# A change to a kernel

A Trainium2 kernel in Tile for eight cores. Each change is traced through the code before it is run; then its result is given, and at the end why.

## The inputs

From the reference program:

~~~python
kernel_name = 'mk_seq_postln_d1_jaxref_r8_bc137d'
~~~

The reference program's inputs, by name, type and shape, before any split over the cores:

~~~text
L0_attn_x: bfloat16 [4, 1024, 128]
L0_attn_W_in: bfloat16 [384, 128]
L0_attn_W_out: bfloat16 [128, 192]
L0_attn_conv_w: bfloat16 [192, 1, 3]
L0_attn_conv_b: bfloat16 [192]
L0_attn_dt_w: bfloat16 [192, 192]
L0_attn_dt_b: bfloat16 [192]
L0_attn_A: bfloat16 [192]
L0_attn_Dp: bfloat16 [192]
L0_ffn_gate_w: bfloat16 [8, 128]
L0_ffn_w1: bfloat16 [8, 128, 128]
L0_ffn_b1: bfloat16 [8, 128]
L0_ffn_w2: bfloat16 [8, 128, 128]
L0_ffn_b2: bfloat16 [8, 128]
L0_ffn_w3: bfloat16 [8, 128, 128]
L0_ffn_b3: bfloat16 [8, 128]
L0_ffn_sw1: bfloat16 [128, 128]
L0_ffn_sb1: bfloat16 [128]
L0_ffn_sw2: bfloat16 [128, 128]
L0_ffn_sb2: bfloat16 [128]
L0_ffn_sw3: bfloat16 [128, 128]
L0_ffn_sb3: bfloat16 [128]
~~~

## The kernel

This version passes the check below.

~~~python
import concourse.tile as tile
from concourse import mybir, bass
from concourse.libnrt import PhysicalAddress, get_fabric, logical_to_physical_core_id
BF = mybir.dt.bfloat16
F32 = mybir.dt.float32
ET = mybir.EngineType
OP = mybir.AluOpType
AF = mybir.ActivationFunctionType
AX = mybir.AxisListType
NARM = 128
def input_shard_spec():
    return {}
def _pa(arm, r):
    base = arm.logical - arm.logical % 8
    return PhysicalAddress.from_phys(
        logical_to_physical_core_id(base + r, arm.node_id_4), node_id=arm.node_id_4
    )
def _mask(a, b):
    return get_fabric().get_dma_mask(a.rid, int(a.se_id), b.rid, int(b.se_id))
def _first(m, n):
    return sum(1 << i for i in [i for i in range(16) if m >> i & 1][:n])
def kernel(tc, ins, outs):
    nc = tc.nc
    out = outs[0]
    I = {k.replace("L0_attn_", "").replace("L0_ffn_", ""): v for k, v in ins.items()}
    xf = I["x"][:, :, :].rearrange("b l d -> (b l) d")
    of = out[:, :, :].rearrange("b l d -> (b l) d")
    act = nc.scalar.activation
    mm = nc.tensor.matmul
    V = nc.vector
    G = nc.gpsimd
    def vec192(ap):
        return ap[:].rearrange("(j p) -> p j", p=96)
    with tc.tile_pool(name="sb", bufs=1) as sb, tc.tile_pool(name="wk", bufs=4) as wk, \
            tc.psum_pool(name="ps", bufs=1) as ps, \
            tc.manual_schedule(engines={ET.PE, ET.Activation, ET.DVE, ET.Pool, ET.SP}):
        nth = [0]
        def psum(tag, dt=F32, cols=512):
            if tag == "h3":
                nth[0] += 1
                tag = "h3" + "abc"[nth[0] % 3]
            return ps.tile([128, cols], dt, name="ps_" + tag, tag=tag, bufs=2 if tag in ("h1", "y") else 1)
        def T(shape, name, dt=BF):
            return sb.tile(shape, dt, name=name)
        xin = T([128, 2, 2, 128], "xin")
        xh = T([2, 128], "xh")
        allo = T([128, 8, 4, 128], "allo")
        car = T([96, 2, 2], "car", F32)
        carr = T([96, 2, 2], "carr", F32)
        cars = T([96, 2], "cars", F32)
        win = T([96, 4, 128], "win")
        cwb = T([128, 192, 3], "cwb")
        dtw = T([96, 2, 192], "dtw")
        wo = T([128, 192], "wo")
        vecs = T([96, 4, 2], "vecs")
        vf = T([96, 4, 2], "vf", F32)
        bcol = T([128, 2, 9], "bcol")
        ge = T([8, 128], "ge")
        gec = T([8, 128], "gec")
        gw = T([128, 8], "gw")
        b2 = T([128, 128], "b2")
        w1 = T([128, 9, 128], "w1")
        w3 = T([128, 9, 128], "w3")
        w2r = T([128, 9, 128], "w2r")
        w2 = T([128, 9, 128], "w2")
        w2m = T([128, 9], "w2m", F32)
        b2r = T([128, 128], "b2r")
        b2m = T([128, 1], "b2m", F32)
        ident = T([128, 128], "ident")
        cen = T([128, 128], "cen")
        zz = T([128, 512], "zz")
        ct = T([128, 512], "ct")
        eps = T([128, 1], "eps", F32)
        def dummies(n, dep=None):
            p = psum("cb")
            for _ in range(n):
                mm(p[:], lhsT=zz[:, 0:128] if dep is None else dep, rhs=zz[:], start=True, stop=True)
        V.memset(xh[:], 0.0)
        G.dma_start(out=cwb[:], in_=I["conv_w"][:, :, :].rearrange("(a e) o k -> a (e o) k", a=1).to_broadcast([128, 192, 3]))
        for arm in tc.SwitchCoreId([ET.SP], n=NARM):
            r = arm.logical % 8
            nc.sync.dma_start(out=xin[:], in_=xf[r * 512:(r + 1) * 512, :].rearrange("(h p s) d -> p h s d", h=2, s=2))
            row = (r + 1) * 512 if r % 2 == 0 else r * 512 - 1
            dst = 1 if r % 2 == 0 else 0
            nc.sync.dma_start(out=xh[dst:dst + 1, :], in_=xf[row:row + 1, :])
        winr = I["W_in"][:, :].rearrange("(j p) d -> p j d", p=96)
        nc.scalar.preload_act_table(AF.Silu)
        nc.scalar.dma_start(out=win[:, 2:4, :], in_=winr[:, 2:4, :])
        nc.scalar.dma_start(out=win[:, 0:2, :], in_=winr[:, 0:2, :])
        V.memset(zz[:], 0.0)
        V.memset(ident[:], 1.0)
        dummies(4)
        G.affine_select(out=ident[:], in_=ident[:], compare_op=OP.is_equal, fill=0.0, base=0,
                        pattern=[[-1, 128]], channel_multiplier=1)
        for i, nm in enumerate(["conv_b", "dt_b", "A", "Dp"]):
            G.dma_start(out=vecs[:, i, :], in_=vec192(I[nm]))
        conv_b, dt_b = vecs[:, 0, :], vecs[:, 1, :]
        Aw, Dp = vf[:, 2, :], vf[:, 3, :]
        nc.sync.dma_start(out=dtw[:], in_=I["dt_w"][:, :].rearrange("(j p) c -> p j c", p=96))
        nc.sync.dma_start(out=wo[:], in_=I["W_out"][:, :])
        nc.sync.dma_start(out=ge[:], in_=I["gate_w"][:, :])
        V.memset(carr[:], 0.0)
        V.memset(eps[:], 1e-5)
        V.memset(b2r[:], 0.0)
        V.memset(ct[:], 1.0)
        wT = T([128, 4, 192], "wT")
        xT = T([128, 514], "xT")
        px = [psum(tag, BF, 1024) for tag in ("h3", "y")]
        for t in range(4):
            nc.tensor.transpose(px[t // 2][:, t % 2 * 128:(t % 2 + 1) * 128], xin[:, t // 2, t % 2, :], ident[:])
        pz = psum("h1", BF, 1024)
        for i in range(2, 4):
            nc.tensor.transpose(pz[:, (i - 2) * 96:(i - 1) * 96], win[:, i, :], ident[:96, :96])
        dummies(1)
        pw = psum("h3", BF, 1024)
        for i in range(2):
            nc.tensor.transpose(pw[:, i * 96:(i + 1) * 96], win[:, i, :], ident[:96, :96])
        nc.tensor.transpose(pw[:, 192:194], xh[:], ident[:2, :2])
        for h, copy in ((0, nc.scalar.copy), (1, nc.vector.tensor_copy)):
            copy(xT[:, 1 + 256 * h:257 + 256 * h].rearrange("d (p s) -> d s p", s=2),
                 px[h][:, 0:256].rearrange("d (s p) -> d s p", s=2))
        V.tensor_copy(out=wT[:, 3, :], in_=pz[:, 0:192])
        for k in (1, 0, 2):
            V.tensor_tensor(out=wT[:, k, :], in0=pw[:, 0:192], in1=cwb[:, :, k], op=OP.mult)
            if k == 1:
                for i in range(2):
                    V.tensor_copy(out=xT[:, 513 * i:513 * i + 1], in_=pw[:, 192 + i:193 + i])
        V.tensor_scalar(out=cen[:], in0=ident[:], scalar1=-1.0 / 128, scalar2=None, op0=OP.add)
        xc = T([96, 2, 512], "xc")
        sz = T([96, 2, 512], "sz")
        dt = T([96, 2, 512], "dt")
        ae = T([96, 2, 512], "ae")
        u = T([96, 2, 512], "u")
        w = T([96, 2, 512], "w")
        cs = T([96, 2, 512], "cs")
        q = T([96, 2, 512], "q")
        y1 = T([96, 2, 512], "y1")
        pp = T([96, 2, 512], "pp")
        dwT = T([96, 2, 192], "dwT")
        woT = T([96, 2, 136], "woT")
        woD = T([96, 2, 136], "woD")
        woC = T([96, 2, 136], "woC")
        for j in range(2):
            p = psum("h3")
            mm(p[:96, :], lhsT=wT[:, 3, j * 96:(j + 1) * 96], rhs=xT[:, 1:513], start=True, stop=True)
            act(sz[:, j, :], p[:96, :], AF.Silu)
        for j in range(2):
            p = psum("h1")
            for k in (1, 0, 2):
                mm(p[:96, :], lhsT=wT[:, k, j * 96:(j + 1) * 96], rhs=xT[:, k:k + 512], start=(k == 1), stop=(k == 2))
            act(xc[:, j, :], p[:96, :], AF.Silu, bias=conv_b[:, j:j + 1])
        pd = psum("cb", BF, 1024)
        for cj in range(2):
            for ej in range(2):
                nc.tensor.transpose(pd[:96, cj * 192 + ej * 96:cj * 192 + (ej + 1) * 96],
                                    dtw[:, ej, cj * 96:(cj + 1) * 96], ident[:96, :96])
        po = psum("y")
        for cj in range(2):
            mm(po[:96, cj * 128:(cj + 1) * 128], lhsT=wo[:, cj * 96:(cj + 1) * 96], rhs=cen[:], start=True, stop=True)
        V.tensor_copy(out=dwT[:], in_=pd[:96, 0:384])
        V.tensor_copy(out=woT[:, :, 0:128], in_=po[:96, 0:256].rearrange("p (j d) -> p j d", j=2))
        V.tensor_copy(out=vf[:], in_=vecs[:])
        gst, gmv = T([8, 6], "gst", F32), T([8, 2], "gmv", F32)
        V.bn_stats(out=gst[:], in_=ge[:])
        V.bn_aggr(out=gmv[:], in_=gst[:])
        V.tensor_scalar(out=gec[:], in0=ge[:], scalar1=gmv[:, 0:1], scalar2=None, op0=OP.subtract)
        for j in range(2):
            p = psum("h1")
            for c in range(2):
                mm(p[:96, :], lhsT=dwT[:, c, j * 96:(j + 1) * 96], rhs=xc[:, c, :], start=(c == 0), stop=(c == 1))
            act(dt[:, j, :], p[:96, :], AF.Softplus, bias=dt_b[:, j:j + 1])
        nc.scalar.preload_act_table_set("natural_log_exp_and_others")
        pg = psum("y", BF, 1024)
        nc.tensor.transpose(pg[:, 0:8], gec[:], ident[:8, :8])
        V.tensor_copy(out=gw[:], in_=pg[:, 0:8])
        pg = psum("h3")
        for j in range(2):
            mm(pg[:96, j * 8:(j + 1) * 8], lhsT=wo[:, j * 96:(j + 1) * 96], rhs=gw[:], start=True, stop=True)
        V.tensor_copy(out=woT[:, :, 128:136], in_=pg[:96, 0:16].rearrange("p (j e) -> p j e", j=2))
        for t, nm in ((w2r, "w2"), (w1, "w1"), (w3, "w3")):
            nc.sync.dma_start(out=t[:, 8, :], in_=I["s" + nm][:, :])
            nc.sync.dma_start(out=t[:, 0:8, :], in_=I[nm][:, :, :].rearrange("e d f -> d e f"))
            if t is w2r:
                G.dma_start(out=b2r[0:8, :], in_=I["b2"][:, :])
                G.dma_start(out=b2r[8:9, :], in_=I["sb2"][:].rearrange("(o f) -> o f", o=1))
        for i, (a, s) in enumerate([("b1", "sb1"), ("b3", "sb3")]):
            G.dma_start(out=bcol[:, i, 0:8], in_=I[a][:, :].rearrange("e f -> f e"))
            G.dma_start(out=bcol[:, i, 8:9], in_=I[s][:].rearrange("(f o) -> f o", o=1))
        cc_cm = tc.collective(replica_groups=[list(range(8))], shared_outs=[carr[:], allo[:]], sems=5)
        cc = cc_cm.__enter__()
        rs = cc.sems[0]
        H = [slice(0, 256), slice(256, 512)]
        for j in range(2):
            G.tensor_tensor(out=pp[:, j, :], in0=xc[:, j, :], in1=sz[:, j, :], op=OP.mult)
            V.tensor_scalar(out=woD[:, j, :], in0=woT[:, j, :], scalar1=Dp[:, j:j + 1], scalar2=None, op0=OP.mult)
        vs = [psum(tag)[:, 0:128] for tag in ("y", "h3", "y", "h3")]
        lg = [psum("h1"), psum("h3")]
        def vo(t):
            return vs[t]
        def lgt(t):
            return lg[t // 2][:, t % 2 * 8:(t % 2 + 1) * 8]
        def out_proj(t, ch, wgt, stop=False):
            for j in range(2):
                mm(vo(t), lhsT=ch[:, j, tok(t)], rhs=wgt[:, j, 0:128], start=False, stop=stop and j == 1)
            for j in range(2):
                mm(lgt(t), lhsT=ch[:, j, tok(t)], rhs=wgt[:, j, 128:136], start=False, stop=stop and j == 1 and t % 2 == 1)
        def tok(t, lo=0):
            return slice(lo + 256 * (t // 2) + t % 2, lo + 256 * (t // 2) + 256, 2)
        for t in range(4):
            mm(vo(t), lhsT=xT[:, tok(t, 1)], rhs=cen[:], start=True, stop=False)
            mm(lgt(t), lhsT=xT[:, tok(t, 1)], rhs=gw[:], start=(t % 2 == 0), stop=False)
        dummies(13)
        for t in range(4):
            out_proj(t, pp, woD)
        dummies(3)
        for j in range(2):
            act(ae[:, j, :], dt[:, j, :], AF.Exp, scale=Aw[:, j:j + 1])
            V.tensor_tensor(out=u[:, j, :], in0=xc[:, j, :], in1=dt[:, j, :], op=OP.mult)
        V.reduce_sum(out=w2m[:], in_=w2r[:], axis=AX.X)
        V.tensor_scalar(out=w2m[:], in0=w2m[:], scalar1=-1.0 / 128, scalar2=None, op0=OP.mult)
        def center(e):
            act(w2[:, e, :], w2r[:, e, :], AF.Identity, bias=w2m[:, e:e + 1])
        for e in range(5):
            center(e)
        for j in range(2):
            for h in range(2):
                V.scalar_tensor_tensor(out=w[:, j, H[h]], in0=u[:, j, H[h]], scalar=1.0, in1=ae[:, j, H[h]],
                                       op0=OP.mult, op1=OP.mult, accum_out=car[:, h, j:j + 1])
            G.tensor_tensor(out=q[:, j, H[0]], in0=ae[:, j, H[0]], in1=sz[:, j, H[0]], op=OP.mult)
        for arm in tc.SwitchCoreId([ET.Pool], n=NARM):
            r = arm.logical % 8
            if r % 2 == 0:
                pa = _pa(arm, r ^ 1)
                cc.remote_dma(carr[:], car[:], remote_sem=rs, pid=pa.pnc, routing_id=pa.rid,
                              dma_engine_mask=_first(_mask(arm.pa, pa), 1))
        for arm in tc.SwitchCoreId([ET.Pool], n=NARM):
            if arm.logical % 2:
                cc.wait_inc(rs, 1, acquire=[carr[:]])
        G.tensor_tensor(out=cars[:], in0=carr[:, 0, :], in1=carr[:, 1, :], op=OP.add)
        for j in range(2):
            G.tensor_tensor(out=q[:, j, H[1]], in0=ae[:, j, H[1]], in1=sz[:, j, H[1]], op=OP.mult)
        for j in range(2):
            act(woC[:, j, :], woT[:, j, :], AF.Copy, scale=cars[:, j:j + 1])
        for e in range(5, 9):
            G.tensor_scalar(out=w2[:, e, :], in0=w2r[:, e, :], scalar1=w2m[:, e:e + 1], scalar2=None, op0=OP.add)
        def scan(j, h):
            V.tensor_tensor_scan(out=cs[:, j, H[h]], data0=w[:, j, H[h]], data1=w[:, j, H[h]],
                                 initial=0.0 if h == 0 else car[:, 0, j:j + 1], op0=OP.add, op1=OP.bypass)
        def y1h(h):
            V.tensor_tensor(out=y1[:, :, H[h]], in0=cs[:, :, H[h]], in1=q[:, :, H[h]], op=OP.mult)
            for t in (2 * h, 2 * h + 1):
                out_proj(t, y1, woT, True)
        def carried(h):
            for t in (2 * h, 2 * h + 1):
                out_proj(t, q, woC)
        class LN:
            def __init__(self, src, dst, nm, rstd=None):
                self.src, self.dst = [p[:, 0:128] for p in src], dst
                self.st = T([128, 2, 6], nm + "st", F32)
                self.mv = T([128, 2, 2], nm + "mv", F32)
                self.lv = T([128, 2], nm + "lv", F32)
                self.rstd = T([128, 2], nm + "rs", F32) if rstd is None else rstd
            def stats(self, on_act=(1,)):
                for t in range(2):
                    if t in on_act:
                        act(junk[:], self.src[t], AF.Square, scale=128 ** -0.5, accum_out=self.mv[:, t, 1:2])
                    else:
                        V.bn_stats(out=self.st[:, t, :], in_=self.src[t])
                        V.bn_aggr(out=self.mv[:, t, :], in_=self.st[:, t, :])
            def scales(self):
                act(self.lv[:], self.mv[:, :, 1], AF.Ln, bias=eps[:])
                act(self.rstd[:], self.lv[:], AF.Exp, scale=-0.5)
            def norm2(self, on_act=(1,)):
                for t in range(2):
                    if t in on_act:
                        act(self.dst[:, t, :], self.src[t], AF.Copy, scale=self.rstd[:, t:t + 1])
                    else:
                        V.tensor_scalar(out=self.dst[:, t, :], in0=self.src[t], scalar1=self.rstd[:, t:t + 1], scalar2=None,
                                        op0=OP.mult)
        junk = T([128, 128], "junk")
        x1 = T([128, 4, 128], "x1")
        rs4 = T([128, 4], "rs4", F32)
        x1T = T([128, 512], "x1T")
        L1 = [LN(vs[2 * h:2 * h + 2], x1[:, 2 * h:2 * h + 2], "a%d" % h, rs4[:, 2 * h:2 * h + 2]) for h in range(2)]
        def x1t(h):
            pt = psum("h1", BF, 1024)
            for t in range(2):
                nc.tensor.transpose(pt[:, t * 128:(t + 1) * 128], x1[:, 2 * h + t, :], ident[:])
            return pt
        yo = T([128, 4, 128], "yo")
        def send():
            for arm in tc.SwitchCoreId([ET.Pool], n=NARM):
                r = arm.logical % 8
                pa = _pa(arm, 0)
                def m(s):
                    k = _mask(_pa(arm, s), pa)
                    return k
                for h in range(2):
                    sl = slice(2 * h, 2 * h + 2)
                    if r != 0:
                        cc.remote_dma(allo[:, r, sl], yo[:, sl], remote_sem=cc.sems[1 + 2 * h + (r > 3)],
                                      pid=pa.pnc, routing_id=pa.rid, dma_engine_mask=m(r))
                    else:
                        for i, (lo, hi) in enumerate(((1, 4), (4, 8))):
                            cc.wait_inc(cc.sems[1 + 2 * h + i], sum(bin(m(s)).count("1") for s in range(lo, hi)),
                                        acquire=[allo[:, lo:hi, sl]])
        ofr = of[:, :].rearrange("(r h p s) d -> p r h s d", p=128, h=2, s=2)
        def store():
            for arm in tc.SwitchCoreId([ET.SP], n=NARM):
                if arm.logical % 8 == 0:
                    own = of[0:512, :].rearrange("(h p s) d -> p h s d", h=2, s=2)
                    yor = yo[:].rearrange("p (h s) d -> p h s d", h=2)
                    for h in range(2):
                        nc.sync.dma_start(out=own[:, h], in_=yor[:, h])
                        for lo, hi in ((1, 4), (4, 8)):
                            nc.sync.dma_start(out=ofr[:, lo:hi, h], in_=allo[:, lo:hi, 2 * h:2 * h + 2])
        bc = [128, 2, 8]
        mx, dl, ex, mk, cf = (T([128, 4, 8], nm, F32) for nm in ("mx", "dl", "ex", "mk", "cf"))
        sm, rsm = T([128, 4], "sm", F32), T([128, 4], "rsm", F32)
        c16 = T([128, 4, 8], "c16")
        def top(h):
            rr = lg[h][:, 0:16].rearrange("p (t e) -> p t e", e=8)
            hs = slice(2 * h, 2 * h + 2)
            for t in range(2):
                V.max(out=mx[:, 2 * h + t, :], in_=rr[:, t, :])
            V.tensor_tensor(out=dl[:, hs], in0=rr, in1=mx[:, hs, 0:1].to_broadcast(bc), op=OP.subtract)
        def top2(h):
            rr = lg[h][:, 0:16].rearrange("p (t e) -> p t e", e=8)
            hs = slice(2 * h, 2 * h + 2)
            V.tensor_tensor(out=mk[:, hs], in0=rr, in1=mx[:, hs, 1:2].to_broadcast(bc), op=OP.is_ge)
        scan(0, 0)
        scan(1, 0)
        carried(0)
        y1h(0)
        L1[0].stats((0, 1))
        L1[0].scales()
        carried(1)
        dummies(4)
        scan(0, 1)
        scan(1, 1)
        L1[0].norm2((0, 1))
        y1h(1)
        pt = x1t(0)
        top(0)
        top2(0)
        L1[1].stats()
        V.tensor_copy(out=x1T[:, H[0]], in_=pt[:, 0:256])
        L1[1].scales()
        top(1)
        dummies(1)
        H3ACT = (7,)
        P, S, g, cbs = {}, {}, {}, {}
        def p1(e, sl=slice(0, 512), tag="h1"):
            P.setdefault(e, [None, None])
            if P[e][0] is None:
                P[e][0] = psum(tag)
            mm(P[e][0][:, sl], lhsT=w1[:, e, :], rhs=x1T[:, sl], start=True, stop=True)
        def p3(e, sl=slice(0, 512)):
            P.setdefault(e, [None, None])
            if P[e][1] is None:
                P[e][1] = psum("h3")
            mm(P[e][1][:, sl], lhsT=w3[:, e, :], rhs=x1T[:, sl], start=True, stop=True)
        p1(0, H[0], "y")
        p3(0, H[0])
        p1(1, H[0])
        V.tensor_tensor(out=dl[:], in0=dl[:], in1=rs4[:].unsqueeze(2).to_broadcast([128, 4, 8]), op=OP.mult)
        L1[1].norm2()
        act(ex[:], dl[:], AF.Exp)
        nc.scalar.preload_act_table(AF.Silu)
        dummies(1)
        pt = x1t(1)
        p3(1, H[0])
        p3(2, H[0])
        top2(1)
        V.reduce_sum(out=sm[:], in_=ex[:], axis=AX.X)
        V.tensor_tensor(out=cf[:], in0=ex[:], in1=mk[:], op=OP.mult)
        V.reciprocal(out=rsm[:], in_=sm[:])
        V.tensor_tensor(out=c16[:], in0=cf[:], in1=rsm[:].unsqueeze(2).to_broadcast([128, 4, 8]), op=OP.mult)
        V.tensor_copy(out=x1T[:, H[1]], in_=pt[:, 0:256])
        V.reduce_sum(out=b2m[:], in_=b2r[:], axis=AX.X)
        G.tensor_scalar(out=b2m[:], in0=b2m[:], scalar1=-1.0 / 128, scalar2=None, op0=OP.mult)
        G.tensor_scalar(out=b2[:], in0=b2r[:], scalar1=b2m[:], scalar2=None, op0=OP.add)
        ys = []
        def yt(t):
            return ys[t]
        def residual(t, tag):
            ys.append(psum(tag)[:, 0:128])
            mm(yt(t), lhsT=x1T[:, t * 128:(t + 1) * 128], rhs=ident[:], start=True, stop=False)
        def bias2(t):
            mm(yt(t), lhsT=ct[:, t * 128:(t + 1) * 128], rhs=b2[:], start=False, stop=False)
        def issue_silu(e):
            S[e] = wk.tile([128, 512], BF, name="s1", tag="s1")
            act(S[e][:], P[e][0][:], AF.Silu, bias=bcol[:, 0, e:e + 1])
        def h3_act(e):
            h3 = wk.tile([128, 512], BF, name="h3e", tag="h3e")
            act(h3[:], P[e][1][:], AF.Identity, bias=bcol[:, 1, e:e + 1])
            P[e] = [P[e][0], h3, P[e][1]]
        def glu(e, sl=slice(0, 512)):
            if e not in g:
                g[e] = wk.tile([128, 512], BF, name="g", tag="g", bufs=9)
            if e in H3ACT:
                V.tensor_tensor(out=g[e][:, sl], in0=P[e][1][:, sl], in1=S[e][:, sl], op=OP.mult)
            else:
                V.scalar_tensor_tensor(out=g[e][:, sl], in0=P[e][1][:, sl], scalar=bcol[:, 1, e:e + 1], in1=S[e][:, sl],
                                       op0=OP.add, op1=OP.mult)
        gc = {}
        def scale(e, eng, sl=slice(0, 512)):
            if e not in gc:
                gc[e] = wk.tile([128, 512], BF, name="gc", tag="gc", bufs=8)
            eng.tensor_tensor(out=gc[e][:, sl], in0=g[e][:, sl], in1=cbs[e][:, sl], op=OP.mult)
        def down(e, tiles=range(4), stop=False):
            for t in tiles:
                mm(yt(t), lhsT=gc.get(e, g[e])[:, t * 128:(t + 1) * 128], rhs=w2[:, e, :], start=False, stop=stop)
        half = [slice(0, 256), slice(256, 512)]
        pc = psum("cb", BF, 1024)
        cbd = T([128, 6, 512], "cbd")
        def bcast(e, dst):
            for t in range(4):
                nc.tensor.transpose(dst[:, t * 128:(t + 1) * 128], c16[:, t, e:e + 1].to_broadcast([128, 128]), ident[:])
        bk = psum("y", BF, 1024)
        bcast(0, bk)
        V.tensor_copy(out=cbd[:, 0, :], in_=bk[:, 0:512])
        p1(0, H[1])
        issue_silu(0)
        for t in range(4):
            nc.tensor.transpose(pc[:8, t * 128:(t + 1) * 128], c16[:, t, :], ident[:])
        V.tensor_copy(out=ct[0:8, :], in_=pc[:8, 0:512])
        for e in (1, 2, 3, 5, 4):
            nc.sync.dma_start(out=cbd[:, e, :], in_=ct[e:e + 1, :].unsqueeze(1).to_broadcast([1, 128, 512]))
        for e in range(6):
            cbs[e] = cbd[:, e, :]
        p1(1, H[1])
        issue_silu(1)
        p3(0, H[1])
        glu(0)
        scale(0, G)
        p1(2)
        issue_silu(2)
        p3(1, H[1])
        bk = psum("cb", BF, 1024)
        for e in (6, 7):
            cbs[e] = bk[:, (e - 6) * 512:(e - 5) * 512]
        bcast(6, cbs[6])
        residual(0, "y")
        bias2(0)
        glu(1)
        scale(1, G)
        p1(3)
        issue_silu(3)
        p3(2, H[1])
        bcast(7, cbs[7])
        glu(2)
        p1(4)
        issue_silu(4)
        p3(3)
        glu(3)
        p1(5)
        issue_silu(5)
        p3(4)
        glu(4)
        residual(1, "y")
        bias2(1)
        for h in range(2):
            for e in (2, 3, 4):
                scale(e, G, half[h])
        p1(6)
        issue_silu(6)
        p3(5)
        glu(5)
        p1(7)
        issue_silu(7)
        p3(6)
        glu(6)
        p1(8)
        issue_silu(8)
        p3(7)
        h3_act(7)
        down(0, (0, 1))
        p3(8)
        down(1, (0, 1))
        nc.scalar.preload_act_table_set("natural_log_exp_and_others")
        for t in (2, 3):
            residual(t, "h1")
            bias2(t)
        down(0, (2, 3))
        down(1, (2, 3))
        A, B = (0, 1), (2, 3)
        scale(5, V, half[0])
        scale(6, V, half[0])
        glu(8, half[0])
        glu(7, half[0])
        scale(5, V, half[1])
        scale(7, V, half[0])
        scale(6, V, half[1])
        down(2, A)
        down(5, A)
        down(3, A)
        down(6, A)
        for t in A:
            down(4, (t,))
            down(8, (t,))
            down(7, (t,), True)
        L2 = [LN([yt(2 * h), yt(2 * h + 1)], yo[:, 2 * h:2 * h + 2], "b%d" % h) for h in range(2)]
        L2[0].stats()
        L2[0].scales()
        glu(7, half[1])
        down(2, B)
        down(5, B)
        down(6, B)
        down(3, B)
        down(4, B)
        glu(8, half[1])
        scale(7, V, half[1])
        for t in B:
            down(8, (t,))
            down(7, (t,), True)
        L2[0].norm2()
        L2[1].stats()
        L2[1].scales()
        L2[1].norm2()
        send()
        store()
        cc_cm.__exit__(None, None, None)
~~~

## The check

Each version is built for the chip and then run in the instruction-level simulator with its race detector on. The run must end, and the outputs must be finite and agree with the reference within bounds. A version can fail by a data race, a semaphore race, a deadlock, NaN or inf, wrong values, a read of memory that it has not written, or a refusal by the build. The simulator fills memory that was never written with NaN and refuses most reads of bytes that still belong to an earlier tile. Tile gives a tile its slot at its first write; tiles of one tag take their slots in the order in which the code first writes them, while other ready work may be reordered; a deadlock over slots is found when the kernel is built. The race detector takes semaphore waits and drains, with what follows from them, as order. Queue order serves between TensorE's matmuls and transposes, except in the row-tile case below; on another engine it does not order a compute instruction's write after an earlier compute instruction's read, whatever the distance. It also counts as data races, when nothing orders them, two engines on one PSUM bank and 32-partition quadrant, reads included; two matmuls from different row tiles of one tiling mode into one bank and quadrant; and two Pool instructions in which different Q7 cores both read or both write the same 16 partitions, the cores being counted from each operand's start partition. A wait on an engine's compute instruction covers its earlier compute instructions. Most reads of SBUF or PSUM bytes last written under another tensor's name are refused, padding included.

## Change 1, to the kernel above

~~~diff
--- before.py
+++ after.py
@@ -29,8 +29,6 @@
     mm = nc.tensor.matmul
     V = nc.vector
     G = nc.gpsimd
-    def vec192(ap):
-        return ap[:].rearrange("(j p) -> p j", p=96)
     with tc.tile_pool(name="sb", bufs=1) as sb, tc.tile_pool(name="wk", bufs=4) as wk, \
             tc.psum_pool(name="ps", bufs=1) as ps, \
             tc.manual_schedule(engines={ET.PE, ET.Activation, ET.DVE, ET.Pool, ET.SP}):
@@ -45,15 +43,17 @@
         xin = T([128, 2, 2, 128], "xin")
         xh = T([2, 128], "xh")
         allo = T([128, 8, 4, 128], "allo")
-        car = T([96, 2, 2], "car", F32)
-        carr = T([96, 2, 2], "carr", F32)
-        cars = T([96, 2], "cars", F32)
+        car = T([128, 3], "car", F32)
+        carr = T([128, 3], "carr", F32)
+        cars = T([128, 2], "cars", F32)
+        fold = T([128, 128], "fold", F32)
+        shift = T([128, 128], "shift", F32)
         win = T([96, 4, 128], "win")
         cwb = T([128, 192, 3], "cwb")
         dtw = T([96, 2, 192], "dtw")
         wo = T([128, 192], "wo")
-        vecs = T([96, 4, 2], "vecs")
-        vf = T([96, 4, 2], "vf", F32)
+        vr = T([4, 192], "vr")
+        vf = T([128, 2, 4], "vf", F32)
         bcol = T([128, 2, 9], "bcol")
         ge = T([8, 128], "ge")
         gec = T([8, 128], "gec")
@@ -93,9 +93,8 @@
         G.affine_select(out=ident[:], in_=ident[:], compare_op=OP.is_equal, fill=0.0, base=0,
                         pattern=[[-1, 128]], channel_multiplier=1)
         for i, nm in enumerate(["conv_b", "dt_b", "A", "Dp"]):
-            G.dma_start(out=vecs[:, i, :], in_=vec192(I[nm]))
-        conv_b, dt_b = vecs[:, 0, :], vecs[:, 1, :]
-        Aw, Dp = vf[:, 2, :], vf[:, 3, :]
+            G.dma_start(out=vr[i:i + 1, :], in_=I[nm][:].rearrange("(o c) -> o c", o=1))
+        conv_b, dt_b, Aw, Dp = (vf[:, :, i] for i in range(4))
         nc.sync.dma_start(out=dtw[:], in_=I["dt_w"][:, :].rearrange("(j p) c -> p j c", p=96))
         nc.sync.dma_start(out=wo[:], in_=I["W_out"][:, :])
         nc.sync.dma_start(out=ge[:], in_=I["gate_w"][:, :])
@@ -126,57 +125,71 @@
                 for i in range(2):
                     V.tensor_copy(out=xT[:, 513 * i:513 * i + 1], in_=pw[:, 192 + i:193 + i])
         V.tensor_scalar(out=cen[:], in0=ident[:], scalar1=-1.0 / 128, scalar2=None, op0=OP.add)
-        xc = T([96, 2, 512], "xc")
-        sz = T([96, 2, 512], "sz")
-        dt = T([96, 2, 512], "dt")
-        ae = T([96, 2, 512], "ae")
-        u = T([96, 2, 512], "u")
-        w = T([96, 2, 512], "w")
-        cs = T([96, 2, 512], "cs")
-        q = T([96, 2, 512], "q")
-        y1 = T([96, 2, 512], "y1")
-        pp = T([96, 2, 512], "pp")
-        dwT = T([96, 2, 192], "dwT")
-        woT = T([96, 2, 136], "woT")
-        woD = T([96, 2, 136], "woD")
-        woC = T([96, 2, 136], "woC")
+        xc, sz, dt, ae, u, w, cs, q, y1, pp = (T([128, 768], nm) for nm in ("xc", "sz", "dt", "ae", "u", "w", "cs", "q", "y1", "pp"))
+        dwT = T([128, 2, 192], "dwT")
+        woT = T([128, 2, 136], "woT")
+        woD = T([128, 2, 136], "woD")
+        woC = T([128, 2, 136], "woC")
+        COL = [slice(0, 512), slice(512, 768)]
+        LOW = [slice(0, 64), slice(64, 128)]
+        def proj(p, j, ks):
+            for k in ks:
+                st = dict(start=(k == ks[0]), stop=(k == ks[-1]))
+                lo = min(k, 2) if k < 3 else 1
+                if j == 0:
+                    mm(p[:], lhsT=wT[:, k, 0:128], rhs=xT[:, lo:lo + 512], **st)
+                else:
+                    for h in range(2):
+                        mm(p[LOW[h], 0:256], lhsT=wT[:, k, 128:192], rhs=xT[:, lo + 256 * h:lo + 256 * h + 256], **st)
         for j in range(2):
             p = psum("h3")
-            mm(p[:96, :], lhsT=wT[:, 3, j * 96:(j + 1) * 96], rhs=xT[:, 1:513], start=True, stop=True)
-            act(sz[:, j, :], p[:96, :], AF.Silu)
+            proj(p, j, (3,))
+            act(sz[:, COL[j]], p[:, 0:512 - 256 * j], AF.Silu)
+        pv = psum("cb", BF, 1024)
+        nc.tensor.transpose(pv[:, 0:4], vr[:, 0:128], ident[:4, :4])
+        nc.tensor.transpose(pv[:, 4:8], vr[:, 128:192].unsqueeze(1).to_broadcast([4, 2, 64]), ident[:4, :4])
+        V.tensor_copy(out=vf[:], in_=pv[:, 0:8].rearrange("p (j i) -> p j i", i=4))
         for j in range(2):
             p = psum("h1")
-            for k in (1, 0, 2):
-                mm(p[:96, :], lhsT=wT[:, k, j * 96:(j + 1) * 96], rhs=xT[:, k:k + 512], start=(k == 1), stop=(k == 2))
-            act(xc[:, j, :], p[:96, :], AF.Silu, bias=conv_b[:, j:j + 1])
+            proj(p, j, (1, 0, 2))
+            act(xc[:, COL[j]], p[:, 0:512 - 256 * j], AF.Silu, bias=conv_b[:, j:j + 1])
         pd = psum("cb", BF, 1024)
-        for cj in range(2):
-            for ej in range(2):
-                nc.tensor.transpose(pd[:96, cj * 192 + ej * 96:cj * 192 + (ej + 1) * 96],
-                                    dtw[:, ej, cj * 96:(cj + 1) * 96], ident[:96, :96])
+        for ej in range(2):
+            nc.tensor.transpose(pd[:, ej * 96:(ej + 1) * 96], dtw[:, ej, 0:128], ident[:96, :96])
+            nc.tensor.transpose(pd[:, 192 + ej * 96:192 + (ej + 1) * 96],
+                                dtw[:, ej, 128:192].unsqueeze(1).to_broadcast([96, 2, 64]), ident[:96, :96])
+        wol = [wo[:, 0:128], wo[:, 128:192].unsqueeze(1).to_broadcast([128, 2, 64])]
         po = psum("y")
-        for cj in range(2):
-            mm(po[:96, cj * 128:(cj + 1) * 128], lhsT=wo[:, cj * 96:(cj + 1) * 96], rhs=cen[:], start=True, stop=True)
-        V.tensor_copy(out=dwT[:], in_=pd[:96, 0:384])
-        V.tensor_copy(out=woT[:, :, 0:128], in_=po[:96, 0:256].rearrange("p (j d) -> p j d", j=2))
-        V.tensor_copy(out=vf[:], in_=vecs[:])
+        for j in range(2):
+            mm(po[:, j * 128:(j + 1) * 128], lhsT=wol[j], rhs=cen[:], start=True, stop=True)
+        V.tensor_copy(out=dwT[:], in_=pd[:, 0:384].rearrange("p (j e) -> p j e", j=2))
+        V.tensor_copy(out=woT[:, :, 0:128], in_=po[:, 0:256].rearrange("p (j d) -> p j d", j=2))
+        for i in range(2):
+            G.tensor_tensor(out=fold[:, LOW[i]], in0=ident[:, 0:64], in1=ident[:, 64:128], op=OP.add)
+        G.memset(shift[:, 0:64], 0.0)
+        G.tensor_copy(out=shift[:, 64:128], in_=ident[:, 0:64])
         gst, gmv = T([8, 6], "gst", F32), T([8, 2], "gmv", F32)
         V.bn_stats(out=gst[:], in_=ge[:])
         V.bn_aggr(out=gmv[:], in_=gst[:])
         V.tensor_scalar(out=gec[:], in0=ge[:], scalar1=gmv[:, 0:1], scalar2=None, op0=OP.subtract)
-        for j in range(2):
-            p = psum("h1")
-            for c in range(2):
-                mm(p[:96, :], lhsT=dwT[:, c, j * 96:(j + 1) * 96], rhs=xc[:, c, :], start=(c == 0), stop=(c == 1))
-            act(dt[:, j, :], p[:96, :], AF.Softplus, bias=dt_b[:, j:j + 1])
+        p = psum("h1")
+        mm(p[:], lhsT=dwT[:, 0, 0:128], rhs=xc[:, 0:512], start=True, stop=False)
+        for h in range(2):
+            mm(p[:, 256 * h:256 * h + 256], lhsT=dwT[LOW[h], 1, 0:128], rhs=xc[LOW[h], 512:768], start=False, stop=h == 1)
+        act(dt[:, COL[0]], p[:], AF.Softplus, bias=dt_b[:, 0:1])
+        p = psum("h1")
+        for h in range(2):
+            mm(p[LOW[h], 0:256], lhsT=dwT[:, 0, 128:192], rhs=xc[:, 256 * h:256 * h + 256], start=True, stop=False)
+            mm(p[LOW[h], 0:256], lhsT=dwT[LOW[h], 1, 128:192], rhs=xc[LOW[h], 512:768], start=False, stop=True)
+        act(dt[:, COL[1]], p[:, 0:256], AF.Softplus, bias=dt_b[:, 1:2])
         nc.scalar.preload_act_table_set("natural_log_exp_and_others")
         pg = psum("y", BF, 1024)
         nc.tensor.transpose(pg[:, 0:8], gec[:], ident[:8, :8])
         V.tensor_copy(out=gw[:], in_=pg[:, 0:8])
         pg = psum("h3")
         for j in range(2):
-            mm(pg[:96, j * 8:(j + 1) * 8], lhsT=wo[:, j * 96:(j + 1) * 96], rhs=gw[:], start=True, stop=True)
-        V.tensor_copy(out=woT[:, :, 128:136], in_=pg[:96, 0:16].rearrange("p (j e) -> p j e", j=2))
+            mm(pg[:, j * 8:(j + 1) * 8], lhsT=wol[j], rhs=gw[:], start=True, stop=True)
+        V.tensor_copy(out=woT[:, :, 128:136], in_=pg[:, 0:16].rearrange("p (j e) -> p j e", j=2))
         for t, nm in ((w2r, "w2"), (w1, "w1"), (w3, "w3")):
             nc.sync.dma_start(out=t[:, 8, :], in_=I["s" + nm][:, :])
             nc.sync.dma_start(out=t[:, 0:8, :], in_=I[nm][:, :, :].rearrange("e d f -> d e f"))
@@ -191,7 +204,7 @@
         rs = cc.sems[0]
         H = [slice(0, 256), slice(256, 512)]
         for j in range(2):
-            G.tensor_tensor(out=pp[:, j, :], in0=xc[:, j, :], in1=sz[:, j, :], op=OP.mult)
+            G.tensor_tensor(out=pp[:, COL[j]], in0=xc[:, COL[j]], in1=sz[:, COL[j]], op=OP.mult)
             V.tensor_scalar(out=woD[:, j, :], in0=woT[:, j, :], scalar1=Dp[:, j:j + 1], scalar2=None, op0=OP.mult)
         vs = [psum(tag)[:, 0:128] for tag in ("y", "h3", "y", "h3")]
         lg = [psum("h1"), psum("h3")]
@@ -199,11 +212,13 @@
             return vs[t]
         def lgt(t):
             return lg[t // 2][:, t % 2 * 8:(t % 2 + 1) * 8]
-        def out_proj(t, ch, wgt, stop=False):
-            for j in range(2):
-                mm(vo(t), lhsT=ch[:, j, tok(t)], rhs=wgt[:, j, 0:128], start=False, stop=stop and j == 1)
-            for j in range(2):
-                mm(lgt(t), lhsT=ch[:, j, tok(t)], rhs=wgt[:, j, 128:136], start=False, stop=stop and j == 1 and t % 2 == 1)
+        def out_proj(t, ch, wgt, stop=False, js=(0, 1)):
+            h, o = t // 2, t % 2
+            lw = [(ch[:, tok(t)], wgt[:, 0]), (ch[LOW[h], 512 + o:768:2], wgt[LOW[h], 1])]
+            for j in js:
+                mm(vo(t), lhsT=lw[j][0], rhs=lw[j][1][:, 0:128], start=False, stop=stop and j == js[-1])
+            for j in js:
+                mm(lgt(t), lhsT=lw[j][0], rhs=lw[j][1][:, 128:136], start=False, stop=stop and j == js[-1] and t % 2 == 1)
         def tok(t, lo=0):
             return slice(lo + 256 * (t // 2) + t % 2, lo + 256 * (t // 2) + 256, 2)
         for t in range(4):
@@ -214,19 +229,20 @@
             out_proj(t, pp, woD)
         dummies(3)
         for j in range(2):
-            act(ae[:, j, :], dt[:, j, :], AF.Exp, scale=Aw[:, j:j + 1])
-            V.tensor_tensor(out=u[:, j, :], in0=xc[:, j, :], in1=dt[:, j, :], op=OP.mult)
+            act(ae[:, COL[j]], dt[:, COL[j]], AF.Exp, scale=Aw[:, j:j + 1])
+            V.tensor_tensor(out=u[:, COL[j]], in0=xc[:, COL[j]], in1=dt[:, COL[j]], op=OP.mult)
         V.reduce_sum(out=w2m[:], in_=w2r[:], axis=AX.X)
         V.tensor_scalar(out=w2m[:], in0=w2m[:], scalar1=-1.0 / 128, scalar2=None, op0=OP.mult)
         def center(e):
             act(w2[:, e, :], w2r[:, e, :], AF.Identity, bias=w2m[:, e:e + 1])
         for e in range(5):
             center(e)
-        for j in range(2):
-            for h in range(2):
-                V.scalar_tensor_tensor(out=w[:, j, H[h]], in0=u[:, j, H[h]], scalar=1.0, in1=ae[:, j, H[h]],
-                                       op0=OP.mult, op1=OP.mult, accum_out=car[:, h, j:j + 1])
-            G.tensor_tensor(out=q[:, j, H[0]], in0=ae[:, j, H[0]], in1=sz[:, j, H[0]], op=OP.mult)
+        H = [slice(0, 256), slice(256, 512), slice(512, 768)]
+        for i in (0, 1, 2):
+            V.scalar_tensor_tensor(out=w[:, H[i]], in0=u[:, H[i]], scalar=1.0, in1=ae[:, H[i]],
+                                   op0=OP.mult, op1=OP.mult, accum_out=car[:, i:i + 1])
+        for i in (0, 2):
+            G.tensor_tensor(out=q[:, H[i]], in0=ae[:, H[i]], in1=sz[:, H[i]], op=OP.mult)
         for arm in tc.SwitchCoreId([ET.Pool], n=NARM):
             r = arm.logical % 8
             if r % 2 == 0:
@@ -236,20 +252,19 @@
         for arm in tc.SwitchCoreId([ET.Pool], n=NARM):
             if arm.logical % 2:
                 cc.wait_inc(rs, 1, acquire=[carr[:]])
-        G.tensor_tensor(out=cars[:], in0=carr[:, 0, :], in1=carr[:, 1, :], op=OP.add)
-        for j in range(2):
-            G.tensor_tensor(out=q[:, j, H[1]], in0=ae[:, j, H[1]], in1=sz[:, j, H[1]], op=OP.mult)
-        for j in range(2):
-            act(woC[:, j, :], woT[:, j, :], AF.Copy, scale=cars[:, j:j + 1])
+        G.tensor_tensor(out=cars[:, 0:1], in0=carr[:, 0:1], in1=carr[:, 1:2], op=OP.add)
+        pcar = psum("cb")
+        mm(pcar[:, 0:1], lhsT=shift[:], rhs=car[:, 2:3], start=True, stop=False)
+        mm(pcar[:, 0:1], lhsT=fold[:], rhs=carr[:, 2:3], start=False, stop=True)
+        G.tensor_tensor(out=q[:, H[1]], in0=ae[:, H[1]], in1=sz[:, H[1]], op=OP.mult)
+        act(woC[:, 0, :], woT[:, 0, :], AF.Copy, scale=cars[:, 0:1])
+        nc.scalar.copy(cars[:, 1:2], pcar[:, 0:1])
+        act(woC[:, 1, :], woT[:, 1, :], AF.Copy, scale=cars[:, 1:2])
         for e in range(5, 9):
             G.tensor_scalar(out=w2[:, e, :], in0=w2r[:, e, :], scalar1=w2m[:, e:e + 1], scalar2=None, op0=OP.add)
-        def scan(j, h):
-            V.tensor_tensor_scan(out=cs[:, j, H[h]], data0=w[:, j, H[h]], data1=w[:, j, H[h]],
-                                 initial=0.0 if h == 0 else car[:, 0, j:j + 1], op0=OP.add, op1=OP.bypass)
-        def y1h(h):
-            V.tensor_tensor(out=y1[:, :, H[h]], in0=cs[:, :, H[h]], in1=q[:, :, H[h]], op=OP.mult)
-            for t in (2 * h, 2 * h + 1):
-                out_proj(t, y1, woT, True)
+        def scan(i):
+            V.tensor_tensor_scan(out=cs[:, H[i]], data0=w[:, H[i]], data1=w[:, H[i]],
+                                 initial=car[:, 0:1] if i == 1 else 0.0, op0=OP.add, op1=OP.bypass)
         def carried(h):
             for t in (2 * h, 2 * h + 1):
                 out_proj(t, q, woC)
@@ -328,18 +343,25 @@
             rr = lg[h][:, 0:16].rearrange("p (t e) -> p t e", e=8)
             hs = slice(2 * h, 2 * h + 2)
             V.tensor_tensor(out=mk[:, hs], in0=rr, in1=mx[:, hs, 1:2].to_broadcast(bc), op=OP.is_ge)
-        scan(0, 0)
-        scan(1, 0)
+        def first(x):
+            return x[:].rearrange("p (i f) -> p i f", f=256)[:, 0:3:2, :]
+        scan(0)
+        scan(2)
         carried(0)
-        y1h(0)
+        V.tensor_tensor(out=first(y1), in0=first(cs), in1=first(q), op=OP.mult)
+        for t in (0, 1):
+            out_proj(t, y1, woT, True)
         L1[0].stats((0, 1))
         L1[0].scales()
         carried(1)
+        for t in (2, 3):
+            out_proj(t, y1, woT, False, (1,))
         dummies(4)
-        scan(0, 1)
-        scan(1, 1)
+        scan(1)
         L1[0].norm2((0, 1))
-        y1h(1)
+        V.tensor_tensor(out=y1[:, H[1]], in0=cs[:, H[1]], in1=q[:, H[1]], op=OP.mult)
+        for t in (2, 3):
+            out_proj(t, y1, woT, True, (0,))
         pt = x1t(0)
         top(0)
         top2(0)
~~~

### Trace

1. The diff, in its order:
   - `vec192` goes.
   - `car`/`carr` become [128,3] F32 and `cars` [128,2]. `fold` and `shift` [128,128] F32 are new. `vecs` gives way to `vr` [4,192], and `vf` becomes [128,2,4].
   - Four Pool DMAs fill the rows of `vr`.
   - The ten channel tensors become [128,768]: columns 0:512 hold channels 0-127, and columns 512:768 hold channels 128-191, tokens 0-255 on partitions 0-63 and tokens 256-511 on 64-127. `proj` fills that layout; the first two `psum` loops use it.
   - `pv` (tag cb) transposes `vr`. `pd`, `po` and `pg` use broadcast operands over 128 partitions.
   - Pool writes `fold` and `shift`.
   - The two dt groups (tag h1) are rewritten with 64-partition operands.
   - `out_proj` gets `js` and half-partition operands.
   - w, q, accum and the carry change; `pcar` (tag cb) takes two F32 matmuls.
   - Scans become three; the y1 products and `out_proj` calls are re-ordered.

2. Vectors. `vr[i:i+1, :]` for i = 0..3 writes all four rows. The transposes read `vr[:, 0:128]` into `pv[:, 0:4]` and a doubled 64-column view into `pv[:, 4:8]`, each of [128,4]. `V.tensor_copy(out=vf[:], ...)` reads only those 8 columns as j, i. An even count of bf16 elements from an aligned start satisfies the pairing the Trainium skill (PSUM) gives for transposes. All bytes of `vf` are written before the silu bias `conv_b[:, j:j + 1]`.

3. `proj`. For j=0, k=1: lo=1, `xT[:, 1:513]`; k=0: 0:512; k=2: 2:514; k=3: lo=1. These match the old windows. For j=1, h=0 writes `p[0:64, 0:256]` and h=1 `p[64:128, 0:256]`, both with all 128 rows of `wT` contracted. Could one half's start flag clear the other's sum? The Trainium skill (PSUM) puts the cleared zero region at bank × written quadrants; the halves cover quadrants 0-1 and 2-3, so they stay apart. Their row tile is the full array, so no pair of row tiles arises. ACT reads columns 0:256 only, all written.

4. Weights. `pd[:, 0:384]` is filled by four pieces of 96 columns: 0, 96, 192, 288. The second pair doubles dt_w columns 128:192 over both partition halves, so `dwT[64:128, 1]` equals `dwT[0:64, 1]`. `po` and `pg` double `wo` likewise. `woT[:, :, 0:136]` is whole. `fold[k, m]` is 1 for k = m mod 64; `shift` maps row k<64 to column 64+k. Both are written in full by Pool, from SBUF, along free columns.

5. First dt group. After a K=128 matmul with start=True over `p[:]`, the loop runs `mm(p[:, 256 * h:256 * h + 256], lhsT=dwT[LOW[h], 1, 0:128], rhs=xc[LOW[h], 512:768], start=False, stop=h == 1)`.
   - h=0: rows 0-63, M=128, output partitions 0-127, columns 0:256. Row tile at 0, 64 rows high.
   - h=1: rows 64-127, M=128, output partitions 0-127, columns 256:512. Row tile at 64, same 64-row mode.
   Does anything separate these writes? `p` is one [128,512] F32 tile, 2 KiB, exactly one bank; both write all four quadrants of it. Disjoint columns do not help: the Trainium skill (PSUM) says two TensorE writes from different row tiles into one bank × quadrant collide, and guards by bank × quadrant rather than address.

6. Order between that pair. The matmuls are adjacent on PE. Both read `dwT` (DVE) and `xc[.., 512:768]` (one ACT write covering both halves), so h=0 waits for those and h=1 finds them already met. There is no foreign instruction between them that waits on h=0 and signals h=1: ACT's Softplus reads `p` only after both. Tile gives two TensorE instructions queue order only, and the check excepts row tiles from that order. The full-array matmul before them is another tiling mode and does not form such a pair with either. The h=0/h=1 pair remains unordered on every schedule.

7. Second dt group. h=0: K=128 into `p[0:64, 0:256]`, then row tile 0 into the same partitions. h=1: K=128 into `p[64:128]`, then row tile 64 there. Row tiles 0 and 64 hit quadrants 0-1 and 2-3 respectively, so that group is free of the fault in step 5.

8. `out_proj`. For t=0,1, h=0: `ch[0:64, 512+o:768:2]`, 128 tokens, row tile 0. For t=2,3, h=1: row tile 64. Do both tiles meet in a bank? `vs[t]` are four separate tiles (two y slots, two h3 sub-tags), and `lg[0]` serves t 0,1 while `lg[1]` serves t 2,3. Every bank sees one half only, so this place is closed by `lg[t // 2]` and `vs[t]`.

9. Carry. `car[:, 0:3]` is fully written by three accum outputs. `carr` is memset whole on DVE, and odd cores wait for the remote arrival. `pcar[:, 0:1]`: `shift` moves `car[0:64, 2]`, the first half's sum, to partitions 64-127; `fold` adds the two halves of `carr[:, 2]` on each partition. This equals the carry each half needs. ACT copies `pcar` to `cars[:, 1:2]`; Pool does not touch PSUM. Then `woC[:, 1]` scales by it.

10. Scans. scan(0) and scan(2) start at 0; scan(1) starts from `car[:, 0:1]`. `first(...)` picks 256-blocks 0 and 2 of three, so `y1` H[0] and H[2] exist before the t=0,1 calls and the `js=(1,)` calls of t=2,3. H[1] is written before `js=(0,)`. `q` H[0], H[2] and H[1] are all written before `carried` reads them. Each channel chunk enters once per token.

11. Slots. `pv`, `pd`, dummies and `pcar` take the cb slot in turn; each has its last reader before the next writer in issue order. `pcar` waits on Pool's and DVE's earlier work, and through DVE's on ACT's, none of which waits on later PE work. No cycle shows.

12. Weighing. Layout, carry values, slots and initialisation hold together. The doubled 3-D stationary operands carry a small chance of refusal by the builder, but nothing printed establishes it. The fault met with certainty is the first dt group: two 64-row tiles of one mode write one bank and all its quadrants back to back, with only queue order between them. The forecast is a data race reported as a PSUM conflict.

Verdict before the run: it fails with a data race (chance of passing: 6 in 100).

### Result

The version was refused by the build.

~~~text
AssertionError: matmul: the stationary operand (lhsT) lowers to [[192, 4], [0, 2], [1, 64]], which must be a [K, M] pattern with exactly one free dimension (got 3 dims including the partition dim); slice or rearrange lhsT so its free dims merge (the compiler back end: "RHS AP can only have one free dimension")
~~~

## Trying a fix

The message prints a stationary pattern of three dims, [[192, 4], [0, 2], [1, 64]]: row step 192 over 4 partitions, two copies at step 0, 64 columns. It is `vr[:, 128:192].unsqueeze(1).to_broadcast([4, 2, 64])` in the second `pv` transpose; a transpose's input is the stationary operand. Steps 0 and 1 cannot merge into one free dimension. The change's same slip stands in the `dtw` transpose and in `wol[1]`, used for `po` and `pg`. A repair has to supply 128 plain columns: each source gets 64 more, filled by a copy, which leaves outputs and array tiles as they are. The patch also mends step 5's fault, which this refusal hid: row tiles 0 and 64 share one bank in the first dt group, so each half gets its own PSUM tile.

~~~diff
--- before.py
+++ after.py
@@ -51,7 +51,7 @@
         win = T([96, 4, 128], "win")
         cwb = T([128, 192, 3], "cwb")
-        dtw = T([96, 2, 192], "dtw")
-        wo = T([128, 192], "wo")
-        vr = T([4, 192], "vr")
+        dtw = T([96, 2, 256], "dtw")
+        wo = T([128, 256], "wo")
+        vr = T([4, 256], "vr")
         vf = T([128, 2, 4], "vf", F32)
         bcol = T([128, 2, 9], "bcol")
@@ -94,8 +94,8 @@
                         pattern=[[-1, 128]], channel_multiplier=1)
         for i, nm in enumerate(["conv_b", "dt_b", "A", "Dp"]):
-            G.dma_start(out=vr[i:i + 1, :], in_=I[nm][:].rearrange("(o c) -> o c", o=1))
+            G.dma_start(out=vr[i:i + 1, 0:192], in_=I[nm][:].rearrange("(o c) -> o c", o=1))
         conv_b, dt_b, Aw, Dp = (vf[:, :, i] for i in range(4))
-        nc.sync.dma_start(out=dtw[:], in_=I["dt_w"][:, :].rearrange("(j p) c -> p j c", p=96))
-        nc.sync.dma_start(out=wo[:], in_=I["W_out"][:, :])
+        nc.sync.dma_start(out=dtw[:, :, 0:192], in_=I["dt_w"][:, :].rearrange("(j p) c -> p j c", p=96))
+        nc.sync.dma_start(out=wo[:, 0:192], in_=I["W_out"][:, :])
         nc.sync.dma_start(out=ge[:], in_=I["gate_w"][:, :])
         V.memset(carr[:], 0.0)
@@ -148,5 +148,6 @@
         pv = psum("cb", BF, 1024)
         nc.tensor.transpose(pv[:, 0:4], vr[:, 0:128], ident[:4, :4])
-        nc.tensor.transpose(pv[:, 4:8], vr[:, 128:192].unsqueeze(1).to_broadcast([4, 2, 64]), ident[:4, :4])
+        V.tensor_copy(out=vr[:, 192:256], in_=vr[:, 128:192])
+        nc.tensor.transpose(pv[:, 4:8], vr[:, 128:256], ident[:4, :4])
         V.tensor_copy(out=vf[:], in_=pv[:, 0:8].rearrange("p (j i) -> p j i", i=4))
         for j in range(2):
@@ -155,9 +156,11 @@
             act(xc[:, COL[j]], p[:, 0:512 - 256 * j], AF.Silu, bias=conv_b[:, j:j + 1])
         pd = psum("cb", BF, 1024)
+        V.tensor_copy(out=dtw[:, :, 192:256], in_=dtw[:, :, 128:192])
+        V.tensor_copy(out=wo[:, 192:256], in_=wo[:, 128:192])
         for ej in range(2):
             nc.tensor.transpose(pd[:, ej * 96:(ej + 1) * 96], dtw[:, ej, 0:128], ident[:96, :96])
             nc.tensor.transpose(pd[:, 192 + ej * 96:192 + (ej + 1) * 96],
-                                dtw[:, ej, 128:192].unsqueeze(1).to_broadcast([96, 2, 64]), ident[:96, :96])
-        wol = [wo[:, 0:128], wo[:, 128:192].unsqueeze(1).to_broadcast([128, 2, 64])]
+                                dtw[:, ej, 128:256], ident[:96, :96])
+        wol = [wo[:, 0:128], wo[:, 128:256]]
         po = psum("y")
         for j in range(2):
@@ -173,9 +176,9 @@
         V.bn_aggr(out=gmv[:], in_=gst[:])
         V.tensor_scalar(out=gec[:], in0=ge[:], scalar1=gmv[:, 0:1], scalar2=None, op0=OP.subtract)
-        p = psum("h1")
-        mm(p[:], lhsT=dwT[:, 0, 0:128], rhs=xc[:, 0:512], start=True, stop=False)
         for h in range(2):
-            mm(p[:, 256 * h:256 * h + 256], lhsT=dwT[LOW[h], 1, 0:128], rhs=xc[LOW[h], 512:768], start=False, stop=h == 1)
-        act(dt[:, COL[0]], p[:], AF.Softplus, bias=dt_b[:, 0:1])
+            p = psum("h1")
+            mm(p[:, 0:256], lhsT=dwT[:, 0, 0:128], rhs=xc[:, 256 * h:256 * h + 256], start=True, stop=False)
+            mm(p[:, 0:256], lhsT=dwT[LOW[h], 1, 0:128], rhs=xc[LOW[h], 512:768], start=False, stop=True)
+            act(dt[:, 256 * h:256 * h + 256], p[:, 0:256], AF.Softplus, bias=dt_b[:, 0:1])
         p = psum("h1")
         for h in range(2):
~~~

Every stationary operand now has one free dimension, and every added column is filled before its transpose or matmul reads it. The two 64-row tiles of the first dt group write different banks; the third `h1` tile waits for ACT's read of the first, which closes no cycle. SBUF grows by 512 bytes a partition at most. The build stopped early, so the FP32 carry matmuls, the narrow remote transfer and the half-partition products are untested risks. A pass is likelier than not. Chance of passing: 66 in 100.

The patched version passed the check.

The run confirms that the widened sources and the split dt group build and pass together; the patched version was not run on a chip. The patch cures the refusal and keeps the layout. It gives up the single `p` and single Softplus for the first dt half, and adds three copies. The split was never tested alone, so the run does not prove the race of step 5. Writing each half into its own output partitions, as `proj` does with `p[LOW[h], 0:256]`, would also avoid the doubled operands, so a repair did not have to supply 128 plain columns.

## Why change 1 failed

The deciding rule is the builder's, stated in its own assertion: a stationary operand is a [K, M] pattern with exactly one free dimension, and a transpose hands its data in as that operand. Before the change the stationary operands taken from `dtw` and `wo` were plain column slices, such as `dtw[:, ej, cj * 96:(cj + 1) * 96]`, and the vectors were loaded by DMA with no transpose. `c16[:, t, e:e + 1].to_broadcast([128, 128])` is a broadcast too, but its only free dimension is the repeat, so it was legal.

On a chip. The build refuses this version, so no program exists and nothing reaches a chip.

The trace in hindsight. Step 2 went wrong. It took "a doubled 64-column view into `pv[:, 4:8]`" and checked only output shape, pairing and initialisation, never the view's pattern as lhsT. Step 4 passed the doubled `dtw` and `wo` in the same way. Step 12 did name refusal of the "doubled 3-D stationary operands", but gave it a small chance and ranked a race above it, although a refused build never reaches the race detector.

The race of steps 5 and 6, two 64-row tiles writing one bank and all its quadrants, rests on the PSUM page and the stated check; no run showed it. The patched version does not have it: each half of the first dt group takes its own `psum("h1")`, and ACT reads each tile before its slot is written again.

To carry over. When a change passes a broadcast or otherwise reshaped view as the stationary operand of a matmul or transpose, write out its step and count pairs and confirm that the free dimensions merge into one, before looking for races.
